# A change to a kernel

A Trainium2 kernel in Tile. Each change is traced through the code before it is run; then its result is given, and at the end why.

## The inputs

From the reference program:

~~~python
kernel_name = 'mk_xattn_ffn_d2_seqx_r4_55fe3f'
~~~

The reference program's inputs, by name, type and shape:

~~~text
x: float32 [4, 1024, 256]
ctx_1024: float32 [4, 64, 256]
mask_Bx1xSxS2_ik0: int32 [4, 1, 1024, 64]
L0_xattn_Wq: float32 [256, 256]
L0_xattn_bq: float32 [256]
L0_xattn_Wk: float32 [256, 256]
L0_xattn_bk: float32 [256]
L0_xattn_Wv: float32 [256, 256]
L0_xattn_bv: float32 [256]
L0_xattn_Wo: float32 [256, 256]
L0_xattn_bo: float32 [256]
L0_ffn_q_w: float32 [256, 256]
L0_ffn_k_w: float32 [256, 256]
L0_ffn_v_w: float32 [256, 256]
L0_ffn_out_w: float32 [256, 256]
L0_ffn_gate_w: float32 [256, 256]
L0_ffn_gate_b: float32 [256]
L0_ffn_scale_w: float32 [16, 16]
L0_ffn_n1_g: float32 [256]
L0_ffn_n1_b: float32 [256]
L0_ffn_n2_g: float32 [256]
L0_ffn_n2_b: float32 [256]
L0_ffn_moe_gate_w: float32 [256, 8]
L0_ffn_moe_gate_b: float32 [8]
L0_ffn_w1: float32 [8, 256, 512]
L0_ffn_b1: float32 [8, 512]
L0_ffn_ln_g: float32 [8, 512]
L0_ffn_ln_b: float32 [8, 512]
L0_ffn_w2: float32 [8, 512, 256]
L0_ffn_b2: float32 [8, 256]
L0_ffn_res_scale: float32 [8]
L1_xattn_Wq: float32 [256, 256]
L1_xattn_bq: float32 [256]
L1_xattn_Wk: float32 [256, 256]
L1_xattn_bk: float32 [256]
L1_xattn_Wv: float32 [256, 256]
L1_xattn_bv: float32 [256]
L1_xattn_Wo: float32 [256, 256]
L1_xattn_bo: float32 [256]
L1_ffn_Wg: float32 [8, 256]
L1_ffn_W1: float32 [8, 512, 256]
L1_ffn_W2: float32 [8, 256, 512]
L1_ffn_W3: float32 [8, 512, 256]
~~~

## The kernel

This version passes the check below. Parts that the changes do not touch are left out, as marked.

~~~python
from contextlib import ExitStack, contextmanager
import concourse.bass as bass
import concourse.tile as tile
from concourse import bass_isa, mybir
from concourse._compat import with_exitstack
from concourse.masks import make_identity
F32 = mybir.dt.float32
I32 = mybir.dt.int32
AF = mybir.ActivationFunctionType
ALU = mybir.AluOpType
AX = mybir.AxisListType
PSUM = bass.MemoryType.PSUM
DRAM = bass.MemoryType.DRAM
P = 128
B, S, D, H, HD = 4, 1024, 256, 16, 16
SK = 64
NT = B * S // P
TB = S // P
E, FF = 8, 512
NSLOT = NT + E - 1
CAP = B * S // E
EPS = 1e-5
NEG = -1e9
XS = D + 1
XW = D + E
ROWS = ["bo0", "bv0", "bo1", "bv1", "gb", "n1g", "n1b", "n2g", "n2b"]
def pipeline(bodies):
    bodies, live, done = iter(bodies), [], object()
    while True:
        body = next(bodies, None)
        if body is not None:
            live.append(body)
        if not live:
            break
        live = [g for g in live if next(g, done) is not done]
def rest(n):
    return (iter(()) for _ in range(n))
# ... lines 38 to 57 left out
):
    nc = tc.nc
    const = ctx.enter_context(tc.tile_pool(name="const", bufs=1))
    small = ctx.enter_context(tc.tile_pool(name="small", bufs=6))
    dram = ctx.enter_context(tc.tile_pool(name="dram", bufs=1, space=DRAM))
    banks = {}
    @contextmanager
    def psum(stage, **bufs):
        with ExitStack() as stack:
            for tag, n in bufs.items():
                banks[tag] = stack.enter_context(tc.tile_pool(name=f"{stage}_{tag}", bufs=n, space=PSUM))
            yield
    def new(pool, shape, tag, dt=F32, bufs=None):
        return pool.tile(shape, dt, tag=tag, name=tag, bufs=bufs)
    def two_banks():
        return new(banks["two_banks"], [P, 1024], "two_banks")
    def bank():
        return new(banks["bank"], [P, 512], "bank")
    in_order = set()
    def placed(engine, ins):
        return tc.keep_in_program_order(ins) if engine in in_order else ins
    def matmul(*args, **kw):
        return placed(nc.tensor, nc.tensor.matmul(*args, **kw))
    def transpose(*args):
        return placed(nc.tensor, nc.tensor.transpose(*args))
    def on_pool(ins):
        return placed(nc.gpsimd, ins)
    ident = new(const, [P, P], "ident")
    make_identity(nc, ident)
    ones = new(const, [P, P], "ones")
# ... lines 88 to 90 left out
    before = new(const, [P, P], "before")
# ... lines 92 to 122 left out
    xres = new(const, [P, NT, D], "xres")
# ... lines 124 to 135 left out
    next_row = new(const, [P, E], "next_row")
# ... lines 137 to 146 left out
    nc.gpsimd.memset(zeros, 0.0)
    def moments(src, mv, r):
        st = new(small, [P, 6], "bn_st")
        nc.vector.bn_stats(st, src)
        nc.vector.bn_aggr(mv, st)
        on_pool(nc.gpsimd.tensor_scalar(r, mv[:, 1:2], EPS, None, ALU.add))
        on_pool(nc.gpsimd.tensor_tensor(r, r, mhalf, ALU.pow))
    def normalise(dst, src):
        mv = new(small, [P, 2], "mv")
        r = new(small, [P, 1], "rstd")
        moments(src, mv, r)
        nc.vector.tensor_scalar(dst, src, mv[:, 0:1], r, ALU.subtract, ALU.mult)
    def transposed(pool, src, n, tag):
        ps = bank()
        for i in range(n):
            transpose(ps[:, i * P : (i + 1) * P], src[:, i * P : (i + 1) * P], ident)
        t = new(pool, [P, n, P], tag)
        nc.scalar.copy(t.rearrange("p n q -> p (n q)"), ps[:, : n * P])
        return t
    def product(ps, lhs_t, rhs, extra=None):
        n = lhs_t.shape[1]
        for c in range(n):
            matmul(ps, lhs_t[:, c, :], rhs[:, c, :], start=c == 0, stop=c == n - 1 and extra is None)
        if extra is not None:
            matmul(ps, extra[0], extra[1], start=False, stop=True)
    def gather(dst, src, idx):
        on_pool(
            nc.gpsimd.indirect_dma_start(
                out=dst, out_offset=None, in_=src[:], in_offset=bass.IndirectOffsetOnAxis(ap=idx, axis=0)
            )
        )
    def scatter(dst, idx, src, op=ALU.bypass):
        nc.gpsimd.indirect_dma_start(
            out=dst[:], out_offset=bass.IndirectOffsetOnAxis(ap=idx, axis=0), in_=src[:], in_offset=None, compute_op=op
        )
    def cross_keys(one, layer, xw, queue):
        bk = cols_sb[:, 4 * layer + 2 : 4 * layer + 4]
        w = new(one, [P, 2, 4 * D], f"xw{layer}")
        queue.dma_start(out=w, in_=xw.rearrange("(c p) n -> p c n", p=P))
        ws = [w[:, :, i * D : (i + 1) * D] for i in range(4)]
        k_t = new(one, [P, 2, B * SK], f"k_t{layer}")
        for m in range(2):
            ps = bank()
            product(ps[:, : B * SK], ws[1][:, :, m * P : (m + 1) * P], ctx_sb)
            nc.vector.tensor_scalar(k_t[:, m], ps[:, : B * SK], bk[:, m : m + 1], None, ALU.add)
        return ws, k_t
    def cross_attention(layer, ws, k_t, ahead=None, then=None):
        bq = cols_sb[:, 4 * layer : 4 * layer + 2]
        bo, bv = row[f"bo{layer}"], row[f"bv{layer}"]
        with tc.tile_pool(name=f"xb{layer}", bufs=3) as work:
            wq, _, wv, wo = ws
            def tiles_of_batches():
                for b in range(B):
# ... lines 200 to 229 left out
                    yield from (attend(b * TB + q, q, keys, vals_f, lim) for q in range(TB))
            def attend(t, q, keys, vals_f, lim):
                if ahead is not None:
                    yield from ahead(work, t)
# ... lines 234 to 307 left out
    def self_attention():
        with tc.tile_pool(name="sa1", bufs=1) as one, tc.tile_pool(name="sa2", bufs=2) as work:
            w_q, w_k, w_v, w_gate, w_out = (fw_sb[:, :, i * D : (i + 1) * D] for i in range(5))
            ROW, K1 = 32, HD + 1
            wqz = new(one, [P, 2, D + H], "wqz")
            nc.vector.tensor_copy(wqz[:, :, :D], w_q)
            sw_all = bank()
            for m in range(2):
                sw_b = new(work, [P, P], "xn")
                nc.vector.tensor_scalar(sw_b, ones, sw_col[:, m : m + 1], None, ALU.mult)
                matmul(sw_all[:, m * P : (m + 1) * P], sw_b, ident, start=True, stop=True)
            for c in range(2):
                prod = new(work, [P, D], "xn")
                nc.vector.tensor_tensor(prod, sw_all[:, :D], w_q[:, c, :], ALU.mult)
                nc.vector.tensor_reduce(wqz[:, c, D:], prod.rearrange("p (h d) -> p h d", d=HD), AX.X, ALU.add)
            gb_half = new(one, [P, 2], "gb_half")
            gb_t = bank()
            for m in range(2):
                transpose(gb_t[:, m * P : (m + 1) * P], row["gb"][:, m * P : (m + 1) * P], ident)
            nc.scalar.mul(gb_half, gb_t.rearrange("p (m q) -> p m q", q=P)[:, :2, 0], 0.5)
            k_rows = [new(one, [P, 4, S], f"k_rows{i}") for i in range(2)]
            vals_1 = [new(one, [P, TB * H * K1 + ROW], f"vals_1{i}") for i in range(2)]
            q_pad = [new(one, [P, 4, 4, ROW], f"q_pad{i}") for i in range(3)]
            for t in k_rows + vals_1:
                nc.gpsimd.memset(t, 1.0)
            for t in q_pad:
                nc.gpsimd.memset(t, 0.0)
            acc = new(banks["acc"], [P, 512], "acc")
            def batch(b):
                shapes = dict(mv=[P, TB, 2], rs=[P, TB], q=[P, TB, D])
                got = {n: new(work, s, n, bufs=3 if n in ("mv", "rs") else 2) for n, s in shapes.items()}
                v = vals_1[b % 2][:, : TB * H * K1].rearrange("p (t h d) -> p t h d", t=TB, d=K1)
                return got | dict(k=k_rows[b % 2], v=v, v_flat=vals_1[b % 2], o={})
            SWAP, PRODUCT, ROWS_OF, SHARE = 0.5, 1.25, 0.7, 0.8
            def enter(b, t, i):
                mv, rs = b["mv"][:, i], b["rs"][:, i : i + 1]
                moments(xres[:, t, :], mv, rs)
                xn = new(work, [P, D], "xn")
                nc.vector.tensor_scalar(xn, xres[:, t, :], mv[:, 0:1], rs, ALU.subtract, ALU.mult)
                yield 0
                yield 0
                xn_t = transposed(work, xn, 2, "xn_t")
                yield SWAP
                ps = bank()
                product(ps[:, : D + H], xn_t, wqz)
                sc = new(small, [P, H], "sc")
                nc.scalar.activation(sc, ps[:, D : D + H], AF.Tanh, scale=0.5)
                nc.vector.tensor_scalar(sc, sc, 0.25, 0.25, ALU.mult, ALU.add)
                nc.vector.tensor_tensor(
                    b["q"][:, i].rearrange("p (h d) -> p h d", d=HD),
                    ps[:, :D].rearrange("p (h d) -> p h d", d=HD),
                    sc.unsqueeze(2).to_broadcast([P, H, HD]),
                    ALU.mult,
                )
                yield PRODUCT
                ps = bank()
                product(ps[:, :D], xn_t, w_v)
                nc.vector.tensor_copy(b["v"][:, i, :, :HD], ps[:, :D].rearrange("p (h d) -> p h d", d=HD))
                yield PRODUCT
                ps = bank()
                for m in range(2):
                    product(ps[:, m * P : (m + 1) * P], w_k[:, :, m * P : (m + 1) * P], xn_t)
                if i % 4 == 0:
                    b["kst"] = new(work, [P, 2, 4 * P], "kst", bufs=1)
                kst, at = b["kst"], i % 4 * P
                nc.scalar.copy(kst[:, :, at : at + P], ps[:, :D].rearrange("p (m q) -> p m q", m=2))
                yield PRODUCT
                if i % 4 < 3:
                    return
                for h in range(H):
                    nc.sync.dma_start(
                        out=b["k"][h % 4 * ROW : h % 4 * ROW + HD, h // 4, (i - 3) * P : (i + 1) * P],
                        in_=kst[h % 8 * HD : (h % 8 + 1) * HD, h // 8, :],
                    )
            def rows_of(src, tag):
                ps = bank()
                for n in range(4):
                    transpose(ps[:, n * P : (n + 1) * P], src[:, n].rearrange("p j d -> p (j d)"), ident)
                t = new(work, [P, 4 * P], tag)
                nc.scalar.copy(t, ps)
                return t
            class Unit:
                def __init__(self, n, b):
                    self.b, self.half, self.g = b, n % 8 // 4, n % 4
                    self.pad = q_pad[n % 3]
                    self.es = []
                def spread(self):
                    q = self.b["q"][:, 4 * self.half : 4 * self.half + 4, 4 * HD * self.g : 4 * HD * (self.g + 1)]
                    nc.gpsimd.tensor_copy(self.pad[:, :, :, :HD], q.rearrange("p t (j d) -> p t j d", d=HD))
                    nc.gpsimd.memset(self.pad[:, :, :, HD : HD + 1], 0.0)
                    yield 0
                    yield 0
                    self.q1 = rows_of(self.pad, "q1")
                    self.part = new(small, [P, 4, 4, 2], "tops", bufs=3)
                    yield ROWS_OF
                def first(self, s, js):
                    i, half = s // 2, s % 2
                    for j in js:
                        ps = new(banks["first"], [P, 512], "first")
                        r = slice(j * ROW, (j + 1) * ROW)
                        matmul(
                            ps,
                            self.q1[r, i * P : (i + 1) * P],
                            self.b["k"][r, self.g, half * 512 : (half + 1) * 512],
                            start=True,
                            stop=True,
                        )
                        nc.vector.tensor_reduce(self.part[:, i, j, half : half + 1], ps, AX.X, ALU.max)
                def maxima(self):
                    nc.vector.tensor_reduce(self.pad[:, :, :, HD], self.part, AX.X, ALU.max, negate=True)
                    yield 0
                    self.q2 = rows_of(self.pad, "q2")
                    yield ROWS_OF
                def second(self, k, js):
                    if js[0] == 0:
                        self.es.append(new(work, [P, 4, 512], "e", bufs=3))
                    for j in js:
                        ps = bank()
                        r = slice(j * ROW, (j + 1) * ROW)
                        matmul(
                            ps, self.b["k"][r, self.g, k * P : (k + 1) * P], self.q2[r], start=True, stop=True
                        )
                        nc.scalar.activation(self.es[k][:, j], ps, AF.Exp)
                def weigh(self, k):
                    for j in range(4):
                        v = (k * H + 4 * self.g + j) * K1
                        matmul(
                            acc[j * ROW : (j + 1) * ROW],
                            self.b["v_flat"][:, v : v + ROW],
                            self.es[k][:, j],
                            start=k == 0,
                            stop=k == TB - 1,
                        )
                def done(self):
                    acc_sb = new(work, [P, 512], "acc_sb", bufs=1)
                    nc.scalar.copy(acc_sb, acc)
                    yield 0
                    ps = bank()
                    for n in range(4):
                        transpose(ps[:, n * P : (n + 1) * P], acc_sb[:, n * P : (n + 1) * P], ident)
                    ps4 = ps.rearrange("p (t j d) -> p t j d", t=4, d=ROW)
                    sums = new(small, [P, 4, 4], "sums", bufs=3)
                    nc.vector.reciprocal(sums, ps4[:, :, :, HD])
                    if self.g == 0:
                        self.b["o"][self.half] = new(work, [P, 4, D], "o", bufs=3)
                    o = self.b["o"][self.half][:, :, 4 * HD * self.g : 4 * HD * (self.g + 1)]
                    nc.vector.tensor_tensor(
                        o.rearrange("p t (j d) -> p t j d", d=HD),
                        ps4[:, :, :, :HD],
                        sums.unsqueeze(3).to_broadcast([P, 4, 4, HD]),
                        ALU.mult,
                    )
                    yield ROWS_OF
            def leave(b, t, i):
                o = b["o"][i // 4][:, i % 4]
                o_t = transposed(work, o, 2, "o_t")
                yield SWAP
                ps = bank()
                for m in range(2):
                    product(ps[:, m * P : (m + 1) * P], w_gate[:, :, m * P : (m + 1) * P], o_t)
                g_t = new(work, [P, 2, P], "g_t")
                for m in range(2):
                    nc.scalar.activation(
                        g_t[:, m], ps[:, m * P : (m + 1) * P], AF.Tanh, bias=gb_half[:, m : m + 1], scale=0.5
                    )
                nc.vector.scalar_tensor_tensor(g_t, g_t, 1.0, o_t, ALU.add, ALU.mult)
                yield PRODUCT
                src = new(work, [P, D], "src")
                nc.gpsimd.tensor_scalar(
                    src, xres[:, t, :], b["mv"][:, i, 0:1], b["rs"][:, i : i + 1], ALU.subtract, ALU.mult
                )
                ps = bank()
                product(ps[:, :D], g_t, w_out)
                nc.vector.scalar_tensor_tensor(src, ps[:, :D], 0.5, src, ALU.mult, ALU.add)
                normalise(src, src)
                xr_1 = new(work, [P, XS], "xr", bufs=8)
                xr = xr_1[:, :D]
                nc.gpsimd.tensor_tensor(xr, src, row["n1g"], ALU.mult)
                nc.gpsimd.tensor_tensor(xr, xr, row["n1b"], ALU.add)
                yield PRODUCT
                yield 0
                xr_t = transposed(work, xr, 2, "xr_t")
                yield SWAP
                ps = bank()
                product(ps[:, :E], xr_t, fw_sb[:, :, 5 * D : 5 * D + E])
                if i % 4 == 0:
                    b["lg"], b["xr"] = new(small, [P, 4, E], "lg", bufs=3), []
                b["xr"].append(xr_1)
                nc.vector.tensor_tensor(b["lg"][:, i % 4], ps[:, :E], moe_gb, ALU.add)
                yield SWAP
                if i % 4 == 3:
                    yield from route(t - 3, b["lg"], b["xr"])
# ... lines 500 to 504 left out
            def route(t, lg, xrs):
# ... lines 506 to 530 left out
                nc.vector.tensor_tensor(e, best[1], best[0], ALU.subtract)
                nc.scalar.activation(e, e, AF.Exp)
                yield 0
                ps = bank()
                n = 4 * E
                matmul(ps[:, :n], before, sel.rearrange("p t e -> p (t e)"), start=True, stop=False)
                matmul(ps[:, :n], ones, sums[:, :4].rearrange("p t e -> p (t e)"), start=False, stop=True)
                matmul(ps[:, n : n + E], ones, sums[:, 4], start=True, stop=True)
                nc.vector.tensor_scalar(wsum, e, 1.0, None, ALU.add)
                nc.vector.reciprocal(wsum, wsum)
                nc.vector.tensor_tensor(e, e, wsum, ALU.mult)
                nc.vector.tensor_tensor(wsum, wsum, e, ALU.add)
# ... lines 543 to 546 left out
                nc.vector.tensor_tensor(
                    rank,
                    ps[:, :n].rearrange("p (t e) -> p t e", e=E),
                    next_row.unsqueeze(1).to_broadcast(by_e),
                    ALU.add,
                )
                nc.vector.tensor_tensor(next_row, next_row, ps[:, n : n + E], ALU.add)
                nc.vector.tensor_tensor(rank, rank, sel, ALU.mult)
                nc.vector.tensor_reduce(place[:, t : t + 4], rank, AX.X, ALU.add)
                nc.vector.tensor_copy(place_i[:, t : t + 4], place[:, t : t + 4])
                for i, xr_1 in enumerate(xrs):
                    scatter(xs_d, place_i[:, t + i : t + i + 1], xr_1)
                yield 0
            LEAD, NU, PER = 11, 2 * 4 * B, 8 * TB
            batches = {0: batch(0)}
            units, starts = {}, {}
            def at(step, make):
                starts.setdefault(step, []).append(make)
            of_units, coming, leaving = [], [], []
            on_way = {0: [], 1: []}
            def on(step):
                spent = 0.0
                for g in list(of_units):
                    cost = next(g, None)
                    if cost is None:
                        of_units.remove(g)
                    spent += cost or 0.0
                last = step > 8 * NU + LEAD
                for i, waiting in enumerate((coming, leaving)):
                    now, first = on_way[i], True
                    for g in list(now):
                        if spent > SHARE and not last:
                            return
                        cost = next(g, None)
                        if cost is None:
                            now.remove(g)
                        spent += cost or 0.0
                    while waiting and waiting[0][0] <= step and (spent <= SHARE and len(now) < 2 or last and first):
                        now.append(waiting.pop(0)[1]())
                        spent += next(now[-1])
                        first = False
            pipeline(enter(batches[0], i, i) for i in range(TB))
            def begin(n):
                def make():
                    b = n // 8
                    if b not in batches:
                        batches[b] = batch(b)
                    units[n] = Unit(n, batches[b])
                    return units[n].spread()
                return make
            for n in range(NU):
                at(8 * n - 6, begin(n))
                at(8 * n + 8, lambda n=n: units[n].maxima())
                at(8 * n + 8 + LEAD, lambda n=n: units[n].done())
            for b in range(B):
                for i in range(TB):
                    if b:
                        def come(b=b, i=i):
                            if b not in batches:
                                batches[b] = batch(b)
                            return enter(batches[b], b * TB + i, i)
                        coming.append((PER * (b - 1) + 14, come))
                    out_at = PER * b + 8 * (i // 4 * 4 + 4) + LEAD + 3
                    leaving.append((out_at, lambda b=b, i=i: leave(batches[b], b * TB + i, i)))
            in_order.add(nc.tensor)
            for step in range(-6, 8 * NU + 80):
                n1, n2 = step // 8, (step - LEAD) // 8
                k2 = (step - LEAD) % 8
                u1, u2 = units.get(n1) if step >= 0 else None, units.get(n2) if step >= LEAD else None
                if u2:
                    u2.second(k2, (0, 1))
                if u1:
                    u1.first(step % 8, (2, 3))
                before_ = step - LEAD - 1
                if 0 <= before_ < 8 * NU:
                    units[before_ // 8].weigh(before_ % 8)
                if u2:
                    u2.second(k2, (2, 3))
                if u1:
                    u1.first(step % 8, (0, 1))
                of_units.extend(make() for make in starts.pop(step, ()))
                on(step)
            in_order.clear()
            assert not of_units and not starts and not coming and not leaving and not any(on_way.values())
    def ranks(pool, sel, tag):
        n = NT * E
        ps = bank()
        for i, tri in enumerate((before, ones)):
            matmul(ps[:, i * n : (i + 1) * n], tri, sel.rearrange("p t e -> p (t e)"), start=True, stop=True)
        sums = [new(pool, [P, NT, E], f"{tag}_sum{i}") for i in range(2)]
        nc.vector.tensor_copy(sums[0].rearrange("p t e -> p (t e)"), ps[:, n : 2 * n])
        step = 1
# ... lines 639 to 648 left out
    def routed_ffn():
        with tc.tile_pool(name="rf1", bufs=1) as one, tc.tile_pool(name="rf2", bufs=2) as work:
# ... lines 651 to 656 left out
            tiles = new(one, [P, E], "tiles")
# ... lines 658 to 747 left out
    def choosing_ffn(weights, load):
        by_e, each = [P, NT, E], [P, E]
        with tc.tile_pool(name="cf1", bufs=1) as one, tc.tile_pool(name="cf2", bufs=2) as work:
            def in_all(part):
                ps = bank()
                matmul(ps[:, :E], ones, part, start=True, stop=True)
                return ps[:, :E]
            def count(dst, limit, op):
                nc.vector.tensor_tensor(dst, score, limit.unsqueeze(1).to_broadcast(by_e), op)
                part = new(small, each, "part")
                nc.vector.tensor_reduce(part, dst.rearrange("p t e -> p e t"), AX.X, ALU.add)
                return in_all(part)
# ... lines 760 to 768 left out
            def reach(limit):
                n = new(small, [P, 1], "n_row")
                nc.vector.tensor_scalar(reached, score_f, limit.bitcast(F32), 0.0, ALU.is_ge, ALU.add, accum_out=n)
                ps = bank()
                matmul(ps[:, :1], same_e, n, start=True, stop=True)
                return ps[:, :1]
            def row_limit():
                return new(small, [P, 1], "row_limit", I32)
# ... lines 777 to 873 left out
    with psum("xa", two_banks=2, bank=4), tc.tile_pool(name="xa0", bufs=1) as xa0:
# ... lines 875 to 878 left out
    for e in range(E):
        rows_e = xs_d[e * NT * P : (e + 1) * NT * P].rearrange("(p n) d -> p n d", p=P)
        tc.keep_in_program_order(
            nc.sync.dma_start(out=rows_e, in_=zeros.unsqueeze(1).to_broadcast([P, NT, XS]))
        )
    with psum("sa", first=3, bank=4, acc=1):
        self_attention()
    ctx.enter_context(psum("rest", two_banks=2, bank=4))
    xa1 = ctx.enter_context(tc.tile_pool(name="xa1", bufs=1))
    ew = ctx.enter_context(tc.tile_pool(name="ew", bufs=3))
    keys_1 = cross_keys(xa1, 1, xw1, nc.scalar)
    def load(e, queue=nc.sync):
        tiles = []
        for src, c in ((e1, 2), (e2, 4), (e3, 2)):
            w = new(ew, [P, c, src.shape[2]], f"ew{len(tiles)}")
            queue.dma_start(out=w, in_=src[e].rearrange("(c p) n -> p c n", p=P))
            tiles.append(w)
        return tiles
    weights = {e: load(e, nc.scalar) for e in range(3)}
    routed_ffn()
    def add_ffn(work, t):
        y = new(work, [P, D], "y")
        gather(y, ys_d, pos[:, t : t + 1])
        yield
        on_pool(nc.gpsimd.tensor_tensor(xres[:, t, :], xres[:, t, :], y, ALU.add))
        yield
    def scores(work, t):
        nc.sync.dma_start(out=out[t * P : (t + 1) * P], in_=xres[:, t, :])
        xn = new(work, [P, D], "xn2")
        normalise(xn, xres[:, t, :])
        nc.sync.dma_start(out=tab_d[t * P : (t + 1) * P, :D], in_=xn)
        yield
        xn_t = transposed(work, xn, 2, "xn2_t")
        yield
        ps = bank()
        product(ps[:, :E], xn_t, fw_sb[:, :, 5 * D + E :])
        nc.vector.tensor_copy(score[:, t, :], ps[:, :E])
# ... lines 916 to 919 left out
def kernel(**inputs):
# ... lines 921 to 926 left out
    def xattn(layer, t):
        return _np.concatenate(
            [g[f"L{layer}_xattn_W{n}"].T if t else g[f"L{layer}_xattn_W{n}"] for n in "qkvo"], axis=1
        )
    def col(v):
        return v.reshape(-1, P).T
# ... lines 933 to 962 left out
    args = [
        nc.dram_tensor(k, a.shape, _mybir.dt.from_np(a.dtype), kind="ExternalInput").ap() for k, a in arrays.items()
    ]
    args.append(nc.dram_tensor("out_x", (B * S, D), F32, kind="ExternalOutput").ap())
# ... lines 967 to 971 left out
~~~

## The check

Each version is built for the chip and then run in the instruction-level simulator with its race detector on. The run must end, and the outputs must be finite and agree with the reference within bounds. A version can fail by a data race, a semaphore race, a deadlock, NaN or inf, wrong values, a read of memory that it has not written, or a refusal by the build. The simulator fills memory that was never written with NaN and refuses most reads of bytes that still belong to an earlier tile. Tile gives a tile its slot at its first write; tiles of one tag take their slots in the order in which the code first writes them, while other ready work may be reordered; a deadlock over slots is found when the kernel is built.

## Change 1, to the kernel above

~~~diff
--- before.py
+++ after.py
@@ -6,6 +6,7 @@
 from concourse.masks import make_identity
 F32 = mybir.dt.float32
 I32 = mybir.dt.int32
+F32R = mybir.dt.float32r
 AF = mybir.ActivationFunctionType
 ALU = mybir.AluOpType
 AX = mybir.AxisListType
@@ -24,10 +25,10 @@
 XS = D + 1
 XW = D + E
 ROWS = ["bo0", "bv0", "bo1", "bv1", "gb", "n1g", "n1b", "n2g", "n2b"]
-def pipeline(bodies):
+def pipeline(bodies, most=1000):
     bodies, live, done = iter(bodies), [], object()
     while True:
-        body = next(bodies, None)
+        body = next(bodies, None) if len(live) < most else None
         if body is not None:
             live.append(body)
         if not live:
@@ -73,6 +74,10 @@
         return new(banks["two_banks"], [P, 1024], "two_banks")
     def bank():
         return new(banks["bank"], [P, 512], "bank")
+    def side():
+        halves = banks["side_halves"]
+        halves.reverse()
+        return halves[0]
     in_order = set()
     def placed(engine, ins):
         return tc.keep_in_program_order(ins) if engine in in_order else ins
@@ -156,11 +161,11 @@
         r = new(small, [P, 1], "rstd")
         moments(src, mv, r)
         nc.vector.tensor_scalar(dst, src, mv[:, 0:1], r, ALU.subtract, ALU.mult)
-    def transposed(pool, src, n, tag):
-        ps = bank()
+    def transposed(pool, src, n, tag, room=None, bufs=None):
+        ps = (room or bank)()
         for i in range(n):
             transpose(ps[:, i * P : (i + 1) * P], src[:, i * P : (i + 1) * P], ident)
-        t = new(pool, [P, n, P], tag)
+        t = new(pool, [P, n, P], tag, bufs=bufs)
         nc.scalar.copy(t.rearrange("p n q -> p (n q)"), ps[:, : n * P])
         return t
     def product(ps, lhs_t, rhs, extra=None):
@@ -308,126 +313,156 @@
     def self_attention():
         with tc.tile_pool(name="sa1", bufs=1) as one, tc.tile_pool(name="sa2", bufs=2) as work:
             w_q, w_k, w_v, w_gate, w_out = (fw_sb[:, :, i * D : (i + 1) * D] for i in range(5))
+            acc, shared = (new(banks[n], [P, 512], n) for n in ("acc", "side"))
+            banks["side_halves"] = [shared[:, :256], shared[:, 256:]]
             ROW, K1 = 32, HD + 1
-            wqz = new(one, [P, 2, D + H], "wqz")
-            nc.vector.tensor_copy(wqz[:, :, :D], w_q)
-            sw_all = bank()
+            wq4 = new(one, [P, 2, D], "wq4")
+            nc.vector.tensor_scalar(wq4, w_q, 0.25, None, ALU.mult)
+            wz = new(one, [P, 2, D], "wz")
+            sw_all = side()
             for m in range(2):
                 sw_b = new(work, [P, P], "xn")
                 nc.vector.tensor_scalar(sw_b, ones, sw_col[:, m : m + 1], None, ALU.mult)
                 matmul(sw_all[:, m * P : (m + 1) * P], sw_b, ident, start=True, stop=True)
             for c in range(2):
                 prod = new(work, [P, D], "xn")
-                nc.vector.tensor_tensor(prod, sw_all[:, :D], w_q[:, c, :], ALU.mult)
-                nc.vector.tensor_reduce(wqz[:, c, D:], prod.rearrange("p (h d) -> p h d", d=HD), AX.X, ALU.add)
+                nc.vector.tensor_tensor(prod, sw_all, w_q[:, c, :], ALU.mult)
+                z = new(small, [P, H], "z")
+                nc.vector.tensor_reduce(z, prod.rearrange("p (h d) -> p h d", d=HD), AX.X, ALU.add)
+                nc.vector.tensor_copy(
+                    wz[:, c].rearrange("p (h d) -> p h d", d=HD), z.unsqueeze(2).to_broadcast([P, H, HD])
+                )
             gb_half = new(one, [P, 2], "gb_half")
-            gb_t = bank()
+            gb_t = side()
             for m in range(2):
                 transpose(gb_t[:, m * P : (m + 1) * P], row["gb"][:, m * P : (m + 1) * P], ident)
             nc.scalar.mul(gb_half, gb_t.rearrange("p (m q) -> p m q", q=P)[:, :2, 0], 0.5)
-            k_rows = [new(one, [P, 4, S], f"k_rows{i}") for i in range(2)]
+            k_rows = [new(one, [P, 4, S], f"k_rows{i}", F32R) for i in range(2)]
             vals_1 = [new(one, [P, TB * H * K1 + ROW], f"vals_1{i}") for i in range(2)]
-            q_pad = [new(one, [P, 4, 4, ROW], f"q_pad{i}") for i in range(3)]
-            for t in k_rows + vals_1:
+            m_pad = new(one, [P, 4, 4, ROW], "m_pad")
+            for t in vals_1:
                 nc.gpsimd.memset(t, 1.0)
-            for t in q_pad:
-                nc.gpsimd.memset(t, 0.0)
-            acc = new(banks["acc"], [P, 512], "acc")
+            nc.gpsimd.memset(m_pad, 0.0)
+            ones_r = new(one, [P, P], "ones_r", F32R)
+            nc.vector.tensor_copy(ones_r, ones)
             def batch(b):
-                shapes = dict(mv=[P, TB, 2], rs=[P, TB], q=[P, TB, D])
-                got = {n: new(work, s, n, bufs=3 if n in ("mv", "rs") else 2) for n, s in shapes.items()}
+                shapes = dict(mv=[P, TB, 2], rs=[P, TB])
+                got = {n: new(work, s, n, bufs=3) for n, s in shapes.items()}
                 v = vals_1[b % 2][:, : TB * H * K1].rearrange("p (t h d) -> p t h d", t=TB, d=K1)
-                return got | dict(k=k_rows[b % 2], v=v, v_flat=vals_1[b % 2], o={})
-            SWAP, PRODUCT, ROWS_OF, SHARE = 0.5, 1.25, 0.7, 0.8
+                return got | dict(k=k_rows[b % 2], v=v, v_flat=vals_1[b % 2], o={}, q={}, entered=0)
+            SWAP, PRODUCT = 0.4, 1.1
+            def halves(dst, src):
+                nc.gpsimd.tensor_copy(dst[:, 0], src)
+                nc.gpsimd.tensor_tensor(dst[:, 1], src, dst[:, 0].bitcast(F32), ALU.subtract)
+            def turned(t):
+                return t.rearrange("p (m q) -> p m q", m=2)
+            def by_feature(w, xn_t):
+                ps = side()
+                for m in range(2):
+                    product(ps[:, m * P : (m + 1) * P], w[:, :, m * P : (m + 1) * P], xn_t)
+                return turned(ps)
             def enter(b, t, i):
                 mv, rs = b["mv"][:, i], b["rs"][:, i : i + 1]
                 moments(xres[:, t, :], mv, rs)
                 xn = new(work, [P, D], "xn")
-                nc.vector.tensor_scalar(xn, xres[:, t, :], mv[:, 0:1], rs, ALU.subtract, ALU.mult)
+                nc.gpsimd.tensor_scalar(xn, xres[:, t, :], mv[:, 0:1], rs, ALU.subtract, ALU.mult)
                 yield 0
                 yield 0
-                xn_t = transposed(work, xn, 2, "xn_t")
+                xn_t = transposed(work, xn, 2, "xn_t", side, bufs=3)
                 yield SWAP
-                ps = bank()
-                product(ps[:, : D + H], xn_t, wqz)
-                sc = new(small, [P, H], "sc")
-                nc.scalar.activation(sc, ps[:, D : D + H], AF.Tanh, scale=0.5)
-                nc.vector.tensor_scalar(sc, sc, 0.25, 0.25, ALU.mult, ALU.add)
-                nc.vector.tensor_tensor(
-                    b["q"][:, i].rearrange("p (h d) -> p h d", d=HD),
-                    ps[:, :D].rearrange("p (h d) -> p h d", d=HD),
-                    sc.unsqueeze(2).to_broadcast([P, H, HD]),
-                    ALU.mult,
-                )
+                th = new(work, [P, 2, P], "g_t")
+                nc.scalar.activation(th, by_feature(wz, xn_t), AF.Tanh, scale=0.5)
                 yield PRODUCT
-                ps = bank()
-                product(ps[:, :D], xn_t, w_v)
-                nc.vector.tensor_copy(b["v"][:, i, :, :HD], ps[:, :D].rearrange("p (h d) -> p h d", d=HD))
+                at = i % 4 * P
+                if at == 0:
+                    b["q"][i // 4] = new(work, [P, 2, 2, 4 * P], "qst", F32R, bufs=2)
+                q_f = new(work, [P, 2, P], "qk_f")
+                nc.vector.scalar_tensor_tensor(q_f, th, 1.0, by_feature(wq4, xn_t), ALU.add, ALU.mult)
+                halves(b["q"][i // 4][:, :, :, at : at + P], q_f)
                 yield PRODUCT
-                ps = bank()
-                for m in range(2):
-                    product(ps[:, m * P : (m + 1) * P], w_k[:, :, m * P : (m + 1) * P], xn_t)
-                if i % 4 == 0:
-                    b["kst"] = new(work, [P, 2, 4 * P], "kst", bufs=1)
-                kst, at = b["kst"], i % 4 * P
-                nc.scalar.copy(kst[:, :, at : at + P], ps[:, :D].rearrange("p (m q) -> p m q", m=2))
+                if i % 2 == 0:
+                    b["kst"] = new(work, [P, 2, 2, 2 * P], "kst", F32R, bufs=1)
+                kst = b["kst"]
+                k_f = new(work, [P, 2, P], "qk_f")
+                nc.scalar.copy(k_f, by_feature(w_k, xn_t))
+                halves(kst[:, :, :, i % 2 * P : (i % 2 + 1) * P], k_f)
                 yield PRODUCT
-                if i % 4 < 3:
+                ps = side()
+                product(ps, xn_t, w_v)
+                nc.scalar.copy(b["v"][:, i, :, :HD], ps.rearrange("p (h d) -> p h d", d=HD))
+                yield PRODUCT
+                b["entered"] += 1
+                if i % 2 == 0:
                     return
-                for h in range(H):
-                    nc.sync.dma_start(
-                        out=b["k"][h % 4 * ROW : h % 4 * ROW + HD, h // 4, (i - 3) * P : (i + 1) * P],
-                        in_=kst[h % 8 * HD : (h % 8 + 1) * HD, h // 8, :],
-                    )
-            def rows_of(src, tag):
-                ps = bank()
-                for n in range(4):
-                    transpose(ps[:, n * P : (n + 1) * P], src[:, n].rearrange("p j d -> p (j d)"), ident)
-                t = new(work, [P, 4 * P], tag)
-                nc.scalar.copy(t, ps)
-                return t
+                for g in range(4):
+                    for half in range(2):
+                        nc.sync.dma_start(
+                            out=b["k"].bitcast(F32)[half : P : 2, g, (i - 1) * P : (i + 1) * P],
+                            in_=kst.bitcast(F32)[g % 2 * 64 : g % 2 * 64 + 64, half, g // 2, :],
+                        )
             class Unit:
                 def __init__(self, n, b):
                     self.b, self.half, self.g = b, n % 8 // 4, n % 4
-                    self.pad = q_pad[n % 3]
-                    self.es = []
+                    self.pad = m_pad
+                    self.es, self.ps = [], {}
                 def spread(self):
-                    q = self.b["q"][:, 4 * self.half : 4 * self.half + 4, 4 * HD * self.g : 4 * HD * (self.g + 1)]
-                    nc.gpsimd.tensor_copy(self.pad[:, :, :, :HD], q.rearrange("p t (j d) -> p t j d", d=HD))
-                    nc.gpsimd.memset(self.pad[:, :, :, HD : HD + 1], 0.0)
+                    assert self.b["entered"] >= 4 * (self.half + 1)
+                    q = self.b["q"][self.half].bitcast(F32)
+                    self.q = new(work, [P, 2, 4 * P], "q_rows", F32R, bufs=4)
+                    for half in range(2):
+                        for r in range(2):
+                            nc.sync.dma_start(
+                                out=self.q.bitcast(F32)[r : P : 2, half, :],
+                                in_=q[self.g % 2 * 64 : self.g % 2 * 64 + 64, half, self.g // 2, :],
+                            )
+                    self.part = new(small, [P, 4, 4, 2], "tops", bufs=3)
                     yield 0
-                    yield 0
-                    self.q1 = rows_of(self.pad, "q1")
-                    self.part = new(small, [P, 4, 4, 2], "tops", bufs=3)
-                    yield ROWS_OF
-                def first(self, s, js):
-                    i, half = s // 2, s % 2
+                def first(self, s, js, half):
+                    assert self.b["entered"] == TB
+                    i, at = s // 2, s % 2
                     for j in js:
-                        ps = new(banks["first"], [P, 512], "first")
+                        if half == 0:
+                            self.ps[j] = new(banks["first"], [P, 512], "first")
                         r = slice(j * ROW, (j + 1) * ROW)
                         matmul(
-                            ps,
-                            self.q1[r, i * P : (i + 1) * P],
-                            self.b["k"][r, self.g, half * 512 : (half + 1) * 512],
-                            start=True,
-                            stop=True,
+                            self.ps[j],
+                            self.q[r, half, i * P : (i + 1) * P],
+                            self.b["k"][r, self.g, at * 512 : (at + 1) * 512],
+                            start=half == 0,
+                            stop=half == 1,
                         )
-                        nc.vector.tensor_reduce(self.part[:, i, j, half : half + 1], ps, AX.X, ALU.max)
+                        if half:
+                            nc.vector.tensor_reduce(self.part[:, i, j, at : at + 1], self.ps[j], AX.X, ALU.max)
                 def maxima(self):
-                    nc.vector.tensor_reduce(self.pad[:, :, :, HD], self.part, AX.X, ALU.max, negate=True)
+                    top = new(small, [P, 4, 4], "top4", bufs=2)
+                    nc.vector.tensor_reduce(top, self.part, AX.X, ALU.max, negate=True)
+                    lead = new(small, [P, 4, 4], "lead", F32R, bufs=2)
+                    nc.vector.tensor_copy(lead, top)
+                    nc.vector.tensor_copy(self.pad[:, :, :, 0], lead.bitcast(F32))
+                    nc.vector.tensor_tensor(self.pad[:, :, :, 1], top, lead.bitcast(F32), ALU.subtract)
                     yield 0
-                    self.q2 = rows_of(self.pad, "q2")
-                    yield ROWS_OF
-                def second(self, k, js):
-                    if js[0] == 0:
-                        self.es.append(new(work, [P, 4, 512], "e", bufs=3))
+                    self.m = new(work, [P, 4 * P], "m_rows", F32R)
+                    for n in range(2):
+                        ps = side()
+                        for i in range(2):
+                            src = self.pad[:, 2 * n + i].rearrange("p j d -> p (j d)")
+                            transpose(ps[:, i * P : (i + 1) * P], src, ident)
+                        nc.scalar.copy(self.m[:, 2 * n * P : 2 * (n + 1) * P], ps)
+                        yield SWAP
+                def second(self, k, js, part):
+                    if part == 0 and js[0] == 0:
+                        self.es.append(new(work, [P, 4, 512], "e"))
                     for j in js:
-                        ps = bank()
+                        if part == 0:
+                            self.ps[j, 2] = new(banks["second"], [P, 512], "second")
+                        ps = self.ps[j, 2]
                         r = slice(j * ROW, (j + 1) * ROW)
-                        matmul(
-                            ps, self.b["k"][r, self.g, k * P : (k + 1) * P], self.q2[r], start=True, stop=True
-                        )
-                        nc.scalar.activation(self.es[k][:, j], ps, AF.Exp)
+                        if part < 2:
+                            keys = self.b["k"][r, self.g, k * P : (k + 1) * P]
+                            matmul(ps, keys, self.q[r, part], start=part == 0, stop=False)
+                        else:
+                            matmul(ps, ones_r[r], self.m[r], start=False, stop=True)
+                            nc.scalar.activation(self.es[k][:, j], ps, AF.Exp)
                 def weigh(self, k):
                     for j in range(4):
                         v = (k * H + 4 * self.g + j) * K1
@@ -442,33 +477,33 @@
                     acc_sb = new(work, [P, 512], "acc_sb", bufs=1)
                     nc.scalar.copy(acc_sb, acc)
                     yield 0
-                    ps = bank()
-                    for n in range(4):
-                        transpose(ps[:, n * P : (n + 1) * P], acc_sb[:, n * P : (n + 1) * P], ident)
-                    ps4 = ps.rearrange("p (t j d) -> p t j d", t=4, d=ROW)
-                    sums = new(small, [P, 4, 4], "sums", bufs=3)
-                    nc.vector.reciprocal(sums, ps4[:, :, :, HD])
                     if self.g == 0:
-                        self.b["o"][self.half] = new(work, [P, 4, D], "o", bufs=3)
-                    o = self.b["o"][self.half][:, :, 4 * HD * self.g : 4 * HD * (self.g + 1)]
-                    nc.vector.tensor_tensor(
-                        o.rearrange("p t (j d) -> p t j d", d=HD),
-                        ps4[:, :, :, :HD],
-                        sums.unsqueeze(3).to_broadcast([P, 4, 4, HD]),
-                        ALU.mult,
-                    )
-                    yield ROWS_OF
+                        self.b["o"][self.half] = new(work, [P, 4, D], "o")
+                    for n in range(2):
+                        ps = side()
+                        for i in range(2):
+                            at = (2 * n + i) * P
+                            transpose(ps[:, i * P : (i + 1) * P], acc_sb[:, at : at + P], ident)
+                        ps4 = ps.rearrange("p (t j d) -> p t j d", t=2, d=ROW)
+                        sums = new(small, [P, 2, 4], "sums", bufs=3)
+                        nc.vector.reciprocal(sums, ps4[:, :, :, HD])
+                        o = self.b["o"][self.half][:, 2 * n : 2 * n + 2, 4 * HD * self.g : 4 * HD * (self.g + 1)]
+                        nc.vector.tensor_tensor(
+                            o.rearrange("p t (j d) -> p t j d", d=HD),
+                            ps4[:, :, :, :HD],
+                            sums.unsqueeze(3).to_broadcast([P, 2, 4, HD]),
+                            ALU.mult,
+                        )
+                        yield SWAP
             def leave(b, t, i):
                 o = b["o"][i // 4][:, i % 4]
-                o_t = transposed(work, o, 2, "o_t")
+                o_t = transposed(work, o, 2, "o_t", side)
                 yield SWAP
-                ps = bank()
-                for m in range(2):
-                    product(ps[:, m * P : (m + 1) * P], w_gate[:, :, m * P : (m + 1) * P], o_t)
+                ps = by_feature(w_gate, o_t)
                 g_t = new(work, [P, 2, P], "g_t")
                 for m in range(2):
                     nc.scalar.activation(
-                        g_t[:, m], ps[:, m * P : (m + 1) * P], AF.Tanh, bias=gb_half[:, m : m + 1], scale=0.5
+                        g_t[:, m], ps[:, m], AF.Tanh, bias=gb_half[:, m : m + 1], scale=0.5
                     )
                 nc.vector.scalar_tensor_tensor(g_t, g_t, 1.0, o_t, ALU.add, ALU.mult)
                 yield PRODUCT
@@ -476,19 +511,19 @@
                 nc.gpsimd.tensor_scalar(
                     src, xres[:, t, :], b["mv"][:, i, 0:1], b["rs"][:, i : i + 1], ALU.subtract, ALU.mult
                 )
-                ps = bank()
-                product(ps[:, :D], g_t, w_out)
-                nc.vector.scalar_tensor_tensor(src, ps[:, :D], 0.5, src, ALU.mult, ALU.add)
+                ps = side()
+                product(ps, g_t, w_out)
+                nc.vector.scalar_tensor_tensor(src, ps, 0.5, src, ALU.mult, ALU.add)
                 normalise(src, src)
-                xr_1 = new(work, [P, XS], "xr", bufs=8)
+                xr_1 = new(work, [P, XS], "xr", bufs=6)
                 xr = xr_1[:, :D]
                 nc.gpsimd.tensor_tensor(xr, src, row["n1g"], ALU.mult)
                 nc.gpsimd.tensor_tensor(xr, xr, row["n1b"], ALU.add)
                 yield PRODUCT
                 yield 0
-                xr_t = transposed(work, xr, 2, "xr_t")
+                xr_t = transposed(work, xr, 2, "xr_t", side)
                 yield SWAP
-                ps = bank()
+                ps = side()
                 product(ps[:, :E], xr_t, fw_sb[:, :, 5 * D : 5 * D + E])
                 if i % 4 == 0:
                     b["lg"], b["xr"] = new(small, [P, 4, E], "lg", bufs=3), []
@@ -531,11 +566,13 @@
                 nc.vector.tensor_tensor(e, best[1], best[0], ALU.subtract)
                 nc.scalar.activation(e, e, AF.Exp)
                 yield 0
-                ps = bank()
+                ps = side()
                 n = 4 * E
                 matmul(ps[:, :n], before, sel.rearrange("p t e -> p (t e)"), start=True, stop=False)
                 matmul(ps[:, :n], ones, sums[:, :4].rearrange("p t e -> p (t e)"), start=False, stop=True)
                 matmul(ps[:, n : n + E], ones, sums[:, 4], start=True, stop=True)
+                upto = new(small, [P, 5 * E], "upto", bufs=2)
+                nc.scalar.copy(upto, ps[:, : 5 * E])
                 nc.vector.tensor_scalar(wsum, e, 1.0, None, ALU.add)
                 nc.vector.reciprocal(wsum, wsum)
                 nc.vector.tensor_tensor(e, e, wsum, ALU.mult)
@@ -546,11 +583,11 @@
                 rank = new(small, by_e, "rank4", bufs=2)
                 nc.vector.tensor_tensor(
                     rank,
-                    ps[:, :n].rearrange("p (t e) -> p t e", e=E),
+                    upto[:, :n].rearrange("p (t e) -> p t e", e=E),
                     next_row.unsqueeze(1).to_broadcast(by_e),
                     ALU.add,
                 )
-                nc.vector.tensor_tensor(next_row, next_row, ps[:, n : n + E], ALU.add)
+                nc.vector.tensor_tensor(next_row, next_row, upto[:, n:], ALU.add)
                 nc.vector.tensor_tensor(rank, rank, sel, ALU.mult)
                 nc.vector.tensor_reduce(place[:, t : t + 4], rank, AX.X, ALU.add)
                 nc.vector.tensor_copy(place_i[:, t : t + 4], place[:, t : t + 4])
@@ -564,28 +601,31 @@
                 starts.setdefault(step, []).append(make)
             of_units, coming, leaving = [], [], []
             on_way = {0: [], 1: []}
+            RATE, ENOUGH, MOST, left = 1.5, 0.5, 1.8, [0.0]
             def on(step):
-                spent = 0.0
+                left[0] = min(left[0] + RATE, MOST)
                 for g in list(of_units):
                     cost = next(g, None)
                     if cost is None:
                         of_units.remove(g)
-                    spent += cost or 0.0
+                    left[0] -= cost or 0.0
                 last = step > 8 * NU + LEAD
                 for i, waiting in enumerate((coming, leaving)):
                     now, first = on_way[i], True
                     for g in list(now):
-                        if spent > SHARE and not last:
+                        if left[0] < ENOUGH and not last:
                             return
                         cost = next(g, None)
                         if cost is None:
                             now.remove(g)
-                        spent += cost or 0.0
-                    while waiting and waiting[0][0] <= step and (spent <= SHARE and len(now) < 2 or last and first):
+                        left[0] -= cost or 0.0
+                    while waiting and waiting[0][0] <= step and (
+                        left[0] >= ENOUGH and len(now) < 2 or last and first
+                    ):
                         now.append(waiting.pop(0)[1]())
-                        spent += next(now[-1])
+                        left[0] -= next(now[-1])
                         first = False
-            pipeline(enter(batches[0], i, i) for i in range(TB))
+            pipeline((enter(batches[0], i, i) for i in range(TB)), 3)
             def begin(n):
                 def make():
                     b = n // 8
@@ -605,7 +645,7 @@
                             if b not in batches:
                                 batches[b] = batch(b)
                             return enter(batches[b], b * TB + i, i)
-                        coming.append((PER * (b - 1) + 14, come))
+                        coming.append((PER * (b - 1) + 5, come))
                     out_at = PER * b + 8 * (i // 4 * 4 + 4) + LEAD + 3
                     leaving.append((out_at, lambda b=b, i=i: leave(batches[b], b * TB + i, i)))
             in_order.add(nc.tensor)
@@ -613,17 +653,17 @@
                 n1, n2 = step // 8, (step - LEAD) // 8
                 k2 = (step - LEAD) % 8
                 u1, u2 = units.get(n1) if step >= 0 else None, units.get(n2) if step >= LEAD else None
-                if u2:
-                    u2.second(k2, (0, 1))
-                if u1:
-                    u1.first(step % 8, (2, 3))
+                def round_(js, others):
+                    for part in range(3):
+                        if u2:
+                            u2.second(k2, js, part)
+                        if u1 and part < 2:
+                            u1.first(step % 8, others, part)
+                round_((0, 1), (2, 3))
                 before_ = step - LEAD - 1
                 if 0 <= before_ < 8 * NU:
                     units[before_ // 8].weigh(before_ % 8)
-                if u2:
-                    u2.second(k2, (2, 3))
-                if u1:
-                    u1.first(step % 8, (0, 1))
+                round_((2, 3), (0, 1))
                 of_units.extend(make() for make in starts.pop(step, ()))
                 on(step)
             in_order.clear()
@@ -881,7 +921,7 @@
         tc.keep_in_program_order(
             nc.sync.dma_start(out=rows_e, in_=zeros.unsqueeze(1).to_broadcast([P, NT, XS]))
         )
-    with psum("sa", first=3, bank=4, acc=1):
+    with psum("sa", first=3, second=3, acc=1, side=1):
         self_attention()
     ctx.enter_context(psum("rest", two_banks=2, bank=4))
     xa1 = ctx.enter_context(tc.tile_pool(name="xa1", bufs=1))
~~~

### Trace

1. Hunks in order.
 - `F32R` is added, and `pipeline` gets `most`.
 - `side()` swaps two 256-column halves of one PSUM bank. `transposed` takes `room` and `bufs`.
 - Setup: `wqz` becomes `wq4` and `wz`. `k_rows` becomes F32R without a memset. `q_pad` x3 becomes `m_pad` x1, and `ones_r` is new.
 - `batch` loses its `q` tile; `q` becomes a dict.
 - `enter`: `qst` [P,2,2,512] bufs 2, `qk_f` [P,2,P] bufs 2 (pool default), `kst` per two tiles bufs 1, V moved last, interleaving DMAs.
 - `Unit`: `q_rows` bufs 4, `m_rows` 2, `e` 3 to 2, matmuls in parts.
 - `done`, `leave` and `route` use `side()`; `upto` is new.
 - Budget: RATE 1.5, ENOUGH 0.5, MOST 1.8. Entry offset 14 becomes 5.
 - PSUM: 3+3+1+1 = 8 banks.

2. Is every byte of `k_rows` written without the memset? `out=b["k"].bitcast(F32)[half : P : 2, g, ...]` covers even rows with half 0 and odd rows with half 1, over all g and, for i = 1, 3, 5, 7, all 1024 columns. `self.q` is covered by r = 0, 1 and both halves. Row 32j+2d+half holds feature d of head j. Each q part multiplies k hi and k lo, so the sum is right. Covered.

3. Does the maximum row work? `m_pad` is zeroed, columns 0 and 1 get `lead` and the rest, and `ones_r[r]` sums a head's 32 rows. The 0.25 of the scale 0.25·(tanh+1) moves into `wq4`. Maxima run at steps 8n+8 to 8n+10, and the second pass starts at 8n+11. Consistent.

4. Do `second` and `first` put different row tiles in one bank? Each j has its own tile, and all parts of j use row tile j. The Trainium skill's PSUM page forbids different row tiles writing one bank at once; separate tiles avoid that. The next tile of a tag waits only for reductions or exponentials of earlier matmuls. `e` with two slots: `weigh(k-2)` is issued a step before e[k] is written. Closed.

5. Does entry offset 5 overwrite K or V that batch b-2 still needs? A body advances at most one call a step. Call 7 (V) is at 64(b-1)+11 at the earliest, and the last `weigh` of batch b-2 is issued earlier in that same step. The K DMA is call 8, step +12; the last second pass is step +10. Tight, but in program order.

6. `kst` bufs 1 in the prologue: body 2's K call (round 7) precedes body 1's DMA call (round 8) in code order. The DMA needs only the old `kst`, which is already written, and nothing holds the prologue's engines in program order. The DMA can go ahead and free the slot. No cycle here.

7. `qst` bufs 2: who frees the slots? Tiles are first written in the order b0h0, b0h1, b1h0, b1h1. Their readers are the DMAs in `spread`, started by `at(8 * n - 6, begin(n))`. b0h0 is last read by unit 3 at step 18, b0h1 by unit 7 at step 50, b1h0 by unit 11 at step 82. So b1h1 cannot be placed before unit 7's spread.

8. When does batch 1 write b1h1? Its bodies come from step 5. Running the budget by hand:
 - Bodies 0 and 1 start at 5; both do the transpose at 7. Body 0 does th 8, q 9, k 10, v 11, ends 12. Body 1 does q 12, k 13, v 14, ends 15.
 - Body 2 starts 13, q 17, k 18, v 19, ends 20. Body 3 starts 15, transpose 19, th 20, q 21, k 22, v 23, ends 24.
 - Body 4 starts 22, transpose 24, th 25, q at step 26: left 1.8, less 0.4 for a unit, then less 1.1.
 The line `if at == 0: b["q"][i // 4] = new(..., "qst", F32R, bufs=2)` thus asks for b1h1 at step 26, 24 steps before the spread that frees its slot. Leaving bodies do not compete until step 46.

9. Does earlier b1h0 get through? It is asked for at step 9 and waits for unit 3's spread, step 18. That spread needs a `q_rows` slot: four slots serve units 0 to 3, so it needs no release. The scheduler may take that DMA early. b1h0 closes.

10. Can unit 7's spread likewise be taken early? `self.q = new(work, ..., "q_rows", F32R, bufs=4)`: units 4, 5, 6, 7 take the slots of 0, 1, 2, 3. Unit 7 needs unit 3's `q_rows` freed, whose last reader is `second` at 8·3+11+7 = step 42. Those matmuls are held by `in_order.add(nc.tensor)`, so TensorE must pass every matmul traced before step 42.

11. Can TensorE reach step 42 while body 4's `halves` waits? That `halves` holds `q_f` of body 4 in one `qk_f` slot. `k_f` of body 4 (step 27) takes the other, is split into `kst` and frees it. `q_f` of body 5, a few steps later, takes it and also waits, since its `halves` writes the same unplaced b1h1. Then `k_f` of body 5 has no slot, so `nc.scalar.copy(k_f, by_feature(w_k, xn_t))` cannot run.

12. That copy is the only reader of a `side` half. Body 5's K call lands in the low thirties: it is at call 2 by step 27, each later call costs at most 1.1, and the rate is 1.5 less about 0.2 for units. The next product on that half must wait for the copy. Body 5's V takes the other half; the next `side()` user (body 6's transpose, or a `maxima` or `done` transpose) takes the blocked one. Such users occur every 8 steps, so this matmul is traced before step 42.

13. The ring: the `side` matmul waits for the `k_f` copy; that for a `qk_f` slot; that for `halves`; that for a `qst` slot; that for unit 7's spread; that for unit 3's `q_rows`; that for matmuls TensorE issues only after the blocked one. Could a free-pool slot choice break it? Both `qst` slots are held (b0h1, b1h0), and b1h0 is held until step 82, so no.

14. Remaining places: `route` copies `ps` to `upto` before any yield, and other `side()` results are consumed before a yield. Hidden lines of `route` are left out. SBUF growth (`qst`, `q_rows`, `m_rows`) is largely offset by the removed `q`, `q1`, `q2`, third `e` and third `o`; the total cannot be formed.

15. Weighing: values and coverage hold up. The slot ring at batch 1's second half depends on fixed code order and slot counts, so it should be met on every schedule. The forecast is a deadlock over slots, found at the build.

Verdict before the run: it deadlocks (chance of passing: 9 in 100).

### Result

The version deadlocked.

~~~text
DeadlockException: Deadlock detected!
Tile sums4_9733 (needed by I-9734, InstMemset from kernel.py::562) is waiting for a slot of tag 'sums4' (without tag= or offset=, a tile's tag is its name) of pool 'small' (bufs=2); all of that tag's slots are held by sums4_5795, sums4_8871.
Tile src_5359 (needed by I-5360, InstTensorScalarPtr from kernel.py::511) is waiting for a slot of tag 'src' (without tag= or offset=, a tile's tag is its name) of pool 'sa2' (bufs=2); all of that tag's slots are held by src_5028, src_5089.
Tile q_rows_4715 (needed by I-4716, InstDMACopy from kernel.py::414) is waiting for a slot of tag 'q_rows' (without tag= or offset=, a tile's tag is its name) of pool 'sa2' (bufs=4); all of that tag's slots are held by q_rows_3030, q_rows_3444, q_rows_3877, q_rows_4303.
Tile qst_3883 (needed by I-3890, InstTensorCopy from kernel.py::355) is waiting for a slot of tag 'qst' (without tag= or offset=, a tile's tag is its name) of pool 'sa2' (bufs=2); all of that tag's slots are held by qst_2638, qst_3002.
Tile qk_f_4197 (needed by I-4202, InstTensorCopy from kernel.py::387) is waiting for a slot of tag 'qk_f' (without tag= or offset=, a tile's tag is its name) of pool 'sa2' (bufs=2); all of that tag's slots are held by qk_f_3884, qk_f_4138.
If the tiles on a line above must be live at the same time, raise bufs= for their tag or give some of them another tag.
  line 1007, in kernel: with _tile.TileContext(nc) as tc:
~~~

## Trying a fix

Steps 7 to 13 found this ring. `qst_3883` is b1h1, kept out by b0h1 and b1h0; `qk_f_4197` is body 5's `k_f`; `q_rows_4715` is unit 6, one unit sooner than traced. `th` sharing `g_t`'s two slots with two leaving bodies is the same slip.

~~~diff
--- before.py
+++ after.py
@@ -371,13 +371,12 @@
                 xn_t = transposed(work, xn, 2, "xn_t", side, bufs=3)
                 yield SWAP
-                th = new(work, [P, 2, P], "g_t")
+                th = new(work, [P, 2, P], "th")
                 nc.scalar.activation(th, by_feature(wz, xn_t), AF.Tanh, scale=0.5)
                 yield PRODUCT
                 at = i % 4 * P
                 if at == 0:
-                    b["q"][i // 4] = new(work, [P, 2, 2, 4 * P], "qst", F32R, bufs=2)
-                q_f = new(work, [P, 2, P], "qk_f")
+                    b["q"][i // 4] = new(work, [P, 2, 4 * P], "qst", bufs=3)
+                q_f = b["q"][i // 4][:, :, at : at + P]
                 nc.vector.scalar_tensor_tensor(q_f, th, 1.0, by_feature(wq4, xn_t), ALU.add, ALU.mult)
-                halves(b["q"][i // 4][:, :, :, at : at + P], q_f)
                 yield PRODUCT
                 if i % 2 == 0:
@@ -408,12 +407,13 @@
                 def spread(self):
                     assert self.b["entered"] >= 4 * (self.half + 1)
-                    q = self.b["q"][self.half].bitcast(F32)
+                    q = self.b["q"][self.half]
+                    q_f = new(work, [P, 4 * P], "q_f", bufs=1)
                     self.q = new(work, [P, 2, 4 * P], "q_rows", F32R, bufs=4)
-                    for half in range(2):
-                        for r in range(2):
-                            nc.sync.dma_start(
-                                out=self.q.bitcast(F32)[r : P : 2, half, :],
-                                in_=q[self.g % 2 * 64 : self.g % 2 * 64 + 64, half, self.g // 2, :],
-                            )
+                    for r in range(2):
+                        nc.sync.dma_start(
+                            out=q_f[r : P : 2, :],
+                            in_=q[self.g % 2 * 64 : self.g % 2 * 64 + 64, self.g // 2, :],
+                        )
+                    halves(self.q, q_f)
                     self.part = new(small, [P, 4, 4, 2], "tops", bufs=3)
                     yield 0
~~~

Three `qst` slots let b1h1 take b0h0's place, freed at step 18, before step 26. Holding plain q and splitting it after the spread makes three slots 12 KiB instead of 16; `q_f` and `th` add 2 KiB each, so the total is unchanged. The same two values reach the matmuls. `th` no longer waits behind leaving bodies. What remains is a fault that the deadlock hid, in F32R handling or left-out lines; passing is likelier than not. Chance of passing: 72 in 100.

The patched version passed the check.

The pass confirms that the ring is gone; the patched version was not run on a chip. The patch cures it: a third `qst` slot is paid for by storing q unsplit. It gives up splitting q once per tile, since `halves` now runs per unit on doubled rows, and with one `q_f` slot the next unit's loads wait for that split. No message line names `g_t`, so the separate `th` tag is a precaution that no run tested alone.

## Why change 1 failed

The rule is the scheduler's: a tile keeps its slot until its accessors finish, and a later tile of the tag waits for that when no slot is free. Where the in-order TensorE stream needs the waiter before it reaches the matmuls that those accessors depend on, no order exists. Before the change, `q=[P, TB, D]` in two slots held a whole batch each, so batch 1's queries never waited for batch 0's.

On a chip. The build stops while the instructions are being ordered, so no program exists and nothing reaches a chip.

The trace in hindsight. Steps 7 to 13 decided it, step 8 above all: the request "at step 26" agrees with the message's numbering. Step 10 followed unit 7's wait for unit 3's slot, last read at step 42; the ring already closes one unit sooner, at step 34, which only tightens it. Step 11 is borne out by the two `qk_f` slots held and the third tile waiting. Step 12 is false in the order of the `side` users. By the printed budget body 6's transpose is at step 31, before body 5's K call at 32, and body 6's `th` (32) and unit 3's `maxima` transpose (33) come before body 5's V (33). So `th` takes the other half and the `maxima` transpose that of the copy, still before step 34's matmuls; both halves lie in one bank of one tile, where Tile serializes two engines, so `th`'s product already waits for the copy; no message line names it, but the ring stands. Step 14 left `route` and the space total open; the patched version built and ran with both.

To carry over. When a change to a software-pipelined kernel lets a producer stage start earlier, or lets its slots hold less work ahead, compare, for each tag, the step that asks for a new tile with the step that traces the last reader of the slot it reuses. If the reader comes later, follow whether anything held up behind the blocked producer, such as the in-order matmuls here, is needed to reach that reader.
